# A change to a kernel

A Trainium2 kernel in raw Bass. Each change is traced through the code before it is run; then its result is given, and at the end why.

## The inputs

The reference program's inputs, by name, type and shape:

~~~text
x: float32 [1, 4096, 512]
ctx_1024: float32 [1, 3202, 512]
g_xattn: float32 [1]
g_ffn: float32 [1]
L0_xattn_w_sim: float32 [1536]
L0_xattn_b_sim: float32 [1]
L0_xattn_W_qv: float32 [2048, 512]
L0_xattn_b_qv: float32 [512]
L0_ffn_w_router: float32 [512, 8]
L0_ffn_b_router: float32 [8]
L0_ffn_w1: float32 [8, 512, 2048]
L0_ffn_b1: float32 [8, 2048]
L0_ffn_w2: float32 [8, 2048, 512]
L0_ffn_b2: float32 [8, 512]
~~~

## The kernel

This version passes the check below. Parts that the changes do not touch are left out, as marked.

~~~python
from contextlib import ExitStack
import concourse.bass as bass
from concourse import mybir
ALU = mybir.AluOpType
ACT = mybir.ActivationFunctionType
F32 = mybir.dt.float32
F16 = mybir.dt.float16
I32 = mybir.dt.int32
U32 = mybir.dt.uint32
AX = mybir.AxisListType
RMAX = bass.bass_isa.ReduceOp.max
P = 128
# ... lines 13 to 22 left out
    def __init__(self, eng, sem, call, per, start=0):
        self.eng, self.sem, self.per, self.n = eng, sem, per, 0
# ... lines 25 to 40 left out
def cutter(arena):
    off = [0]
    def take(shape, dtype, at=None):
        n = 1
        for s in shape:
            n *= s
        words = n * (2 if dtype == F16 else 4) // 4
        a = off[0] if at is None else at
        if at is None:
            off[0] += words
        assert a + words <= arena.shape[1], (a + words, arena.shape)
        v = arena[:, a:a + words]
        if dtype != F32:
            v = v.bitcast(dtype)
        names = "abcdef"[:len(shape)]
        if len(shape) > 1:
            v = v.rearrange(f"p ({' '.join(names)}) -> p {' '.join(names)}",
                            **{names[i]: shape[i] for i in range(1, len(shape))})
        return v
    return take, off
class ExpertWeights:
    CH = 8
    SK = 6
    def __init__(self, nc, st, arena, at, w1, b1, w2):
        def sem(name):
            return st.enter_context(nc.semaphore(name))
        self.w1, self.b1, self.w2 = w1, b1, w2
        self.E, self.D, self.F = E, D, F = w1.shape
        self.KD, self.KF = D // P, F // P
        take, _ = cutter(arena[:, at:])
        self.w1s = take([2, self.KD * F], F16)
        self.w2s = None
# ... lines 73 to 75 left out
        self.wp2, self.s1, self.s2, self.inv1, self.inv2, self.hb, self.hp2, self.sh = (
            take([1], F32) for _ in range(8))
        self.en = take([E], F32)
# ... lines 79 to 84 left out
    def load(self, sp, e, second):
        D, F, KF = self.D, self.F, self.KF
        for c in range(4):
            if second:
                src = self.w2[bass.ds(e, 1), c * (F // 4):(c + 1) * (F // 4), :]\
                    .rearrange("o (j p) d -> p (o j) d", p=P)
                dst = self.raw.rearrange("p (j d) -> p j d", d=D)[:, c * (KF // 4):(c + 1) * (KF // 4), :]
            else:
                src = self.w1[bass.ds(e, 1), c * P:(c + 1) * P, :].rearrange("o p f -> (o p) f")
# ... lines 94 to 109 left out
    def scales(self, dve, u, second):
# ... lines 111 to 115 left out
        if second:
            s.step(dve.tensor_scalar(self.s2.bitcast(I32), wp2.bitcast(I32), -1, float((254 + TOP) << 23),
                                     ALU.mult, ALU.add))
            s.link(dve.tensor_scalar(self.inv2, wp2, hp2[:, 0:1], 2.0 ** (-2 * TOP), ALU.mult, ALU.mult))
            s.n += 2
            dve.sem_inc(self.s_step, 2)
        else:
            s.step(dve.tensor_scalar(self.s1.bitcast(I32), wp2.bitcast(I32), -1, float((254 + TOP) << 23),
                                     ALU.mult, ALU.add))
            s.link(dve.scalar_tensor_tensor(out=hb, in0=mw, scalar=float(self.D), in1=self.mb, op0=ALU.mult,
                                            op1=ALU.add))
            s.link(dve.tensor_scalar(hp2.bitcast(I32), hb.bitcast(I32), EXPONENT, None, ALU.bitwise_and))
            dve.tensor_scalar(self.inv1, wp2, 2.0 ** -TOP / LN_SCALE, None, ALU.mult)
            s.link(dve.tensor_scalar(self.sh.bitcast(I32), hp2.bitcast(I32), -1, float((254 + TOP) << 23),
                                     ALU.mult, ALU.add))
    def split(self, second):
        return (self.w2s, self.s2) if second else (self.w1s, self.s1)
    def high_part(self, act, u, c, second):
# ... lines 134 to 137 left out
        act.mul(w[:, 0, c * n:(c + 1) * n], self.raw[:, c * n:(c + 1) * n], sc[:, 0:1]).then_inc(self.s_hi, 1)
# ... lines 139 to 145 left out
class MergeOperands:
    def __init__(self, nc, st, arena, at, NB, w_qv, b_qv, g_x, g_f, w_r, b_r, hc):
        def sem(name):
            return st.enter_context(nc.semaphore(name))
        self.w_qv, self.b_qv, self.g_x, self.g_f, self.w_r, self.b_r, self.hc = w_qv, b_qv, g_x, g_f, w_r, b_r, hc
        self.D = D = w_qv.shape[1]
        self.KD = KD = D // P
        self.FT = FT = 3 * KD
        E = w_r.shape[1]
        take, off = cutter(arena)
        self.Wt = take([FT, 2, D], F16)
        late = take([2 * KD, D], F32)
        self.ft, self.x2 = [None] * 2, [None] * 2
        self.ft[0], self.x2[0] = take([3, 2, KD, 256], F16), take([2, D], F32)
# ... lines 160 to 162 left out
        self.ft[1], self.x2[1] = take([3, 2, KD, 256], F16), take([2, D], F32)
# ... lines 164 to 166 left out
        take, _ = cutter(arena[:, at:])
        self.bqb, self.brb = take([D], F32), take([E], F32)
        self.wr, self.wrs = take([KD, E], F32), take([KD, 2, E], F16)
        self.mx = take([5], F32)
        self.u, self.up2, self.sig, self.rp2, self.rsc = (take([1], F32) for _ in range(5))
        self.sc3 = take([3], F32)
        self.cY, self.cR, self.tx, self.tf, self.rw = (take([1], F32) for _ in range(5))
# ... lines 174 to 182 left out
    def load_feats(self, sp, feats, b, v):
        sp.dma_start_transpose(self.ft[v].rearrange("p f s k i -> p (f s k) i"),
                               feats[bass.ds(b * 256, 256)].rearrange("i f s d -> i (f s d)"))\
            .then_inc(self.f_loaded[v], 16)
    def load_x(self, sp, x, b, v):
        sp.dma_start(self.x2[v], x[bass.ds(b * 256, 256), :].rearrange("(q p) d -> p q d", p=P))\
# ... lines 189 to 195 left out
    def load_weights(self, eng, n):
        part = slice(n * self.KD, (n + 1) * self.KD)
        eng.dma_start(self.W[n], self.w_qv.rearrange("(c p) d -> p c d", p=P)[:, part, :])\
           .then_inc(self.w_loaded[n], 16)
    def sum_part(self, act, n):
# ... lines 201 to 204 left out
        act.activation(self.Wt.rearrange("p c s d -> p (c s d)")[:, 0:size],
# ... lines 206 to 215 left out
    def scales(self, dve):
# ... lines 217 to 220 left out
        s.link(dve.scalar_tensor_tensor(out=t1[:, 0:1], in0=mx[:, 3:4], scalar=32.0, in1=mx[:, 0:1],
                                        op0=ALU.mult, op1=ALU.add))
# ... lines 223 to 228 left out
        s.link(dve.tensor_scalar(sig.bitcast(I32), up2.bitcast(I32), -1, float((254 + TOP) << 23),
                                 ALU.mult, ALU.add))
# ... lines 231 to 234 left out
    def router_scale(self, dve):
# ... lines 236 to 241 left out
        s.link(dve.tensor_scalar(rsc.bitcast(I32), rp2.bitcast(I32), -1, float((254 + TOP) << 23),
                                 ALU.mult, ALU.add))
# ... lines 244 to 253 left out
    def fold_part(self, dve, k):
# ... lines 255 to 258 left out
        s.step(dve.scalar_tensor_tensor(out=self.W[0][:, k, :], in0=self.W[3][:, k, :],
                                        scalar=self.hcn[:, k:k + 1], in1=self.W[0][:, k, :], op0=ALU.mult,
                                        op1=ALU.add))
# ... lines 262 to 272 left out
    def high(self, act, n):
        k = self.ORDER[n]
        act.wait_ge(self.prep, self.scaled if k >= self.KD else self.folded)
        act.mul(self.Wt[:, k, 0, :], self.W[k // self.KD][:, k % self.KD, :], self.sc3[:, k // self.KD:k // self.KD + 1]).then_inc(self.w_hi, 1)
    def merge(self, pe, q, out):
        pe.wait_ge(self.f_loaded[0], 16)
        for n, k in enumerate(self.ORDER):
            pe.wait_ge(self.w_lo, n + 1)
            for s, r in ((0, 0), (0, 1), (1, 0)):
                mm = pe.matmul(out[:, q, :], self.ft[0][:, k // self.KD, s, k % self.KD, q * P:(q + 1) * P],
                               self.Wt[:, k, r, :], start=(n + s + r == 0), stop=(n == self.FT - 1 and s == 1))
        mm.then_inc(self.y_done, 1)
    def low(self, dve, n):
        k = self.ORDER[n]
        dve.wait_ge(self.w_hi, n + 1)
        dve.scalar_tensor_tensor(out=self.Wt[:, k, 1, :], in0=self.W[k // self.KD][:, k % self.KD, :],
                                 scalar=self.sc3[:, k // self.KD:k // self.KD + 1],
                                 in1=self.Wt[:, k, 0, :], op0=ALU.mult, op1=ALU.subtract).then_inc(self.w_lo, 1)
def attention(nc, st, ps, arena, cst, x, ctx, w_sim, b_sim, feats, rows, hc_out, mg):
    D = x.shape[1]
    KD = D // P
    NI, J = x.shape[0], ctx.shape[0]
# ... lines 295 to 312 left out
    take, off = cutter(arena)
    ctxT = take([2 * KD, JT * P], F16)
    qT = take([QT, 2 * KD, P], F16)
    assert off[0] == mg.queries
    qh = take([QT, 2, D], F16)
    eh = take([QT, 2, D], F16)
# ... lines 319 to 322 left out
    S = take([2, J + -J % 4], F32)
    assert off[0] >= mg.end
    at = off[0]
    ctxN = take([JT, 2, D], F16)
    raw = take([JT, D], F32, at + 4 * D)
    at = off[0]
    PT = take([LAST, 2 * TC, P], F16)
    junk = take([CW * TC], F16, at + 4 * D)
    PTl = take([3, P], F16)
    stage = take([2, 2, CW], F16)
    stl = take([3, P], F16)
    xs = take([XR, QT, D], F32)
    feat = take([2, 2, 2, D], F16)
    hq, ehs, tmp, acc = (take([D], F32) for _ in range(4))
    blank = take([rows.shape[1]], F32)
    wmx = take([2], F32)
    bound, qp2, qscale, qrow = (take([1], F32) for _ in range(4))
    ew, ewt = take([U], F32), take([QT], F32)
    csum, gp2, gscale, sinv, pscale = (take([NC], F32) for _ in range(5))
    gmax, gms = take([1], F32), take([1], F32)
    vmax, vp2, vinv, hqs = (take([1], F32) for _ in range(4))
# ... lines 344 to 348 left out
    gtop, ngt, f, fw = (take([1], F32) for _ in range(4))
    lneps, warm = take([1], F32), take([1], F32)
    ident, identf, onesf = cst["ident"], cst["identf"], cst["onesf"]
    hc, wtot, cinv_g = hc_out["hc"], hc_out["wtot"], hc_out["ctx_inv"]
    rowbuf = (row0, hq)
    psS = [ps[:, n, :] for n in range(4)]
    psO = [ps[:, 4 + n, :] for n in range(2)]
    psN = [ps[:, 4 + n, 0:NC] for n in range(2)]
    psV = ps[:, 7, 0:P]
    psT = [ps[:, 6 + n, :].bitcast(F16).rearrange("p (k i) -> p k i", i=P) for n in range(2)]
    psQ = ps[:, 3, :].bitcast(F16).rearrange("p (k i) -> p k i", i=P)
    psY_first = ps[:, 2:4, :]
    psX, psH = ps[:, 0, 0:P], ps[:, 1, 0:KD + 1]
    def sem(name):
        return st.enter_context(nc.semaphore(name))
# ... lines 364 to 377 left out
        sem(s) for s in ("qk_done", "scores_ready", "max_done", "m_step", "exp_done", "hi_done", "p_ready",
                         "l_step", "av_done"))
# ... lines 380 to 394 left out
    def xrow(b, q):
        return xs[:, bass.ds(b % XR, 1), q, :].rearrange("p o d -> p (o d)")
    def sync(sp):
        def load_x(b):
# ... lines 399 to 401 left out
            sp.dma_start(xs[:, bass.ds(b % XR, 1)].rearrange("p o q d -> p (o q) d"),
                         x[bass.ds(b * IB, IB), :].rearrange("(q p) d -> p q d", p=P)).then_inc(x_loaded, 16)
# ... lines 404 to 429 left out
        def store_e(b):
            sp.wait_ge(ln_lo, QT * (b + 1))
            apart(sp, sp_passed)
            sp.dma_start(feats[bass.ds(b * IB, IB), 0].rearrange("(q p) s d -> p q (s d)", p=P),
                         eh.rearrange("p q s d -> p q (s d)")).then_inc(e_out, 16)
        def store_f(u, par):
            sp.wait_ge(f_lo, 2 * u + 2)
            apart(sp, sp_passed)
            sp.dma_start(feats[bass.ds(u * P, P), 1:3].rearrange("p f s d -> p (f s d)"),
                         feat[:, par].rearrange("p f s d -> p (f s d)")).then_inc(f_out[par], 16)
        def blank_rows(t, n):
            sp.dma_start(rows.rearrange("(t p) c -> p t c", p=P)[:, bass.ds(t, n), :], bcast(blank, n))\
# ... lines 442 to 519 left out
        with sp.Fori(2, NB - 2) as b:
# ... lines 521 to 528 left out
    def gpsimd(pool):
# ... lines 530 to 540 left out
        pool.iota(blank[:, D:D + 1].bitcast(U32), pattern=[[0, 1]], base=NI, channel_multiplier=0)\
            .then_inc(made, 1)
        mg.reduce_max(pool)
    def vector(dve):
# ... lines 545 to 565 left out
        def norm_weight(b):
            s = Steps(dve, ew_step, b, EK)
            dve.wait_ge(ln_step, LK * (b + 1))
            for q in range(QT):
                if q:
                    s.wait()
                if isinstance(b, int):
                    s.step(dve.tensor_tensor_reduce(out=tmp, in0=xrow(b, q), in1=w1b, scale=1.0, scalar=0.0,
                                                    op0=ALU.mult, op1=ALU.add, accum_out=ewt[:, q:q + 1]))
                else:
                    dve.tensor_tensor(tmp, xrow(b, q), w1b, ALU.mult).then_inc(ew_made, 1)
                    dve.wait_ge(ew_made, QT * (b - 3) + q + 1)
                    s.step(dve.tensor_reduce(ewt[:, q:q + 1], tmp, AX.X, ALU.add))
            s.wait()
            s.step(dve.tensor_scalar(ew[:, bass.ds(b * QT, QT)], ewt, 1 / LN_SCALE, bs[:, 0:1], ALU.mult, ALU.add))
        def query_rows(u, b, q, row, at):
# ... lines 582 to 587 left out
            s.step(dve.scalar_tensor_tensor(out=row, in0=w23b[:, 0, :], scalar=qscale[:, 0:1], in1=row,
                                            op0=ALU.mult, op1=ALU.add))
# ... lines 590 to 592 left out
        def chunk_scale(c):
# ... lines 594 to 596 left out
            s.link(dve.tensor_scalar(p2.bitcast(I32), psN[c % 2][:, c:c + 1].bitcast(I32), 0.5, float(127 << 22),
                                     ALU.mult, ALU.add))
            s.link(dve.tensor_scalar(p2.bitcast(I32), p2.bitcast(I32), EXPONENT, None, ALU.bitwise_and))
            s.step(dve.tensor_scalar(gscale[:, c:c + 1].bitcast(I32), p2.bitcast(I32), -1, float((254 + TOP) << 23),
                                     ALU.mult, ALU.add))
            s.step(dve.tensor_scalar(sinv[:, c:c + 1], p2, qp2[:, 0:1], 2.0 ** (-2 * TOP), ALU.mult, ALU.mult))
        def common_scale():
# ... lines 604 to 606 left out
            s.link(dve.tensor_scalar(gms.bitcast(I32), gmax.bitcast(I32), -1, float((254 + TOP) << 23),
                                     ALU.mult, ALU.add))
# ... lines 609 to 611 left out
        def value_scale():
# ... lines 613 to 615 left out
            s.link(dve.tensor_scalar(vp2.bitcast(I32), vp2.bitcast(I32), 0.5, float(127 << 22), ALU.mult, ALU.add))
            s.link(dve.tensor_scalar(vp2.bitcast(I32), vp2.bitcast(I32), EXPONENT, None, ALU.bitwise_and))
            s.link(dve.tensor_scalar(vinv.bitcast(I32), vp2.bitcast(I32), -1, float(254 << 23), ALU.mult, ALU.add))
# ... lines 619 to 629 left out
        def tail_low():
            low = slice(COPIES[1], COPIES[1] + JR)
# ... lines 632 to 654 left out
        def row_sum(u, par):
            s = Steps(dve, l_step, u, 2)
            dve.wait_ge(exp_done, NC * (u + 1))
            s.link(dve.tensor_reduce(lt, ls[:, par, :], AX.X, ALU.add))
            s.step(dve.reciprocal(R[:, par:par + 1], lt))
        def pool_top(u, b, par):
# ... lines 661 to 664 left out
            s.link(dve.tensor_tensor(tz[:, 1:2], m[:, par:par + 1], ew[:, bass.ds(u, 1)], ALU.add))
            s.link(dve.tensor_tensor(new, tz[:, 0:1], tz[:, 1:2], ALU.max))
            s.step(dve.tensor_scalar(npool, new, -1.0, None, ALU.mult))
        def pool_rows(u, b, q):
# ... lines 669 to 672 left out
            s.step(dve.scalar_tensor_tensor(out=acc, in0=acc, scalar=rw[:, 0:1], in1=tmp, op0=ALU.mult, op1=ALU.add))
            s.step(dve.scalar_tensor_tensor(out=wt, in0=wt, scalar=rw[:, 0:1], in1=rw[:, 1:2], op0=ALU.mult,
                                            op1=ALU.add))
            s.step(dve.tensor_copy(tz[:, 0:1], new))
        def outputs(u, b, q):
# ... lines 678 to 680 left out
            s.link(dve.tensor_scalar(hq, psO[q], R[:, q:q + 1], hqs[:, 0:1], ALU.mult, ALU.mult))
# ... lines 682 to 765 left out
        s.link(dve.scalar_tensor_tensor(out=bound, in0=wmx[:, 1:2], scalar=32.0, in1=wmx[:, 0:1],
                                        op0=ALU.mult, op1=ALU.add))
        s.link(dve.tensor_scalar(bound, bound, TINY, None, ALU.max))
        s.link(dve.tensor_scalar(qp2.bitcast(I32), bound.bitcast(I32), EXPONENT, None, ALU.bitwise_and))
        s.link(dve.tensor_scalar(qscale.bitcast(I32), qp2.bitcast(I32), -1, float((254 + TOP) << 23),
                                 ALU.mult, ALU.add))
# ... lines 772 to 776 left out
        dve.tensor_copy(ident, identf).then_inc(eye, 1)
# ... lines 778 to 844 left out
        with dve.Fori(2, NB - 1) as b:
# ... lines 846 to 857 left out
    def scalar(act):
# ... lines 859 to 888 left out
        def scores(n, bank, par, c, freed=None):
# ... lines 890 to 1012 left out
        with act.Fori(2, NB - 1) as b:
# ... lines 1014 to 1024 left out
    def tensor(pe):
# ... lines 1026 to 1030 left out
        def turn(j):
# ... lines 1032 to 1034 left out
            for s in range(2):
                for k in range(KD):
                    mm = pe.transpose(psT[j % 2][:, s * KD + k, :], ctxN[:, j, s, k * P:(k + 1) * P], ident)
            mm.then_inc(ct_done, 1)
        def turn_query(q, out):
            pe.wait_ge(row_step, 2 * QT + q + 1)
            for s in range(2):
                for k in range(KD):
                    mm = pe.transpose(out[:, s * KD + k, :], qh[:, q, s, k * P:(k + 1) * P], ident)
            mm.then_inc(q0_done, 1)
# ... lines 1045 to 1051 left out
        def scores(bank, q, c):
            a, z = COLS[c]
            out = psS[bank][:, 0:z - a]
            for k in range(KD):
                for s, r in ((0, 0), (0, 1), (1, 0)):
                    mm = pe.matmul(out, qT[:, q, s * KD + k, :], ctxT[:, r * KD + k, a:z],
                                   start=(k == 0 and s + r == 0), stop=(k == KD - 1 and s == 1))
            mm.then_inc(qk_done, 1)
        def products(u, q, c, first=False):
# ... lines 1061 to 1064 left out
            for j in range(a, z):
                if j == JT - 1:
                    mm = pe.matmul(psO[q], PTl[:, 2, :], ctxN[:, j, 0, :], start=False, stop=True)
                    continue
                for s, r in ((0, 0), (0, 1), (1, 0)):
                    turned = PT[:, c, s * TC + j - a, :] if c < LAST else PTl[:, s, :]
                    mm = pe.matmul(psO[q], turned, ctxN[:, j, r, :], start=(j + s + r == 0), stop=False)
            mm.then_inc(av_done, 1)
# ... lines 1073 to 1099 left out
        sums(3)
        turn(2)
        turn_query(0, psQ)
        turn(3)
        sums(4)
        pe.wait_ge(q0_ready, 1)
        for v in range(2):
            pe.wait_ge(ct_out[v], 2)
        first_scores(0, 0)
        first_scores(0, 1)
        sums(5)
        first_scores(0, 2)
        turn_query(1, psT[0])
        sums(6)
        first_scores(0, 3)
        pe.wait_ge(q0_ready, QT)
        first_scores(1, 0)
        first_scores(0, 4)
        first_scores(1, 1)
        first_scores(0, 5)
        first_scores(0, 6)
        first_scores(1, 2)
        first_scores(1, 3)
        pe.wait_ge(common, 4)
        pe.wait_ge(g_step, GK * NC)
        pe.matmul(psV, vmax.broadcast_to([P, P]), identf, start=True, stop=True).then_inc(v_done, 1)
        first_scores(1, 4)
        first_scores(1, 5)
        first_scores(1, 6)
        half(1, 0, first=True)
        half(1, 1, first=True)
        with pe.Fori(2, NB) as b:
            half(b, 0)
            half(b, 1)
        for i in range(2):
            half(NB, i, last=True)
        pe.wait_ge(scores_ready, NC * U)
        for q in range(QT):
            mg.merge(pe, q, psY_first)
        pe.wait_ge(acc_step, 2 * U)
    return sync, gpsimd, vector, scalar, tensor
def merge_and_route(nc, st, ps, arena, cst, x, feats, rows, x1_out, mg, ew):
    D = x.shape[1]
    KD = D // P
    NI = x.shape[0]
    IB = 256
    NB, QT = NI // IB, IB // P
    E = ew.E
    CAP = rows.shape[0] // E
    NS = E * CAP
    FT = mg.FT
    ROW = rows.shape[1]
    MAXES = {4: 0, 5: 1, 6: 2, 7: 3}
    SCALED = 8
# ... lines 1154 to 1159 stand in the diff
    ft, x2 = mg.ft, mg.x2
    xn = take([QT, D], F32)
    row = [take([QT, ROW], F32) for _ in range(NR)]
    halves = [r.bitcast(F16) for r in row]
    xT = take([QT, 2, KD, P], F16)
    stats, mv = take([QT, 6], F32), take([QT, 2], F32)
    sd, rs, shift = take([QT], F32), take([QT], F32), take([QT], F32)
    lneps = take([1], F32)
    iota8, tok = take([E], F32), take([NI // P], U32)
    lg, lgx, ex = take([QT, E], F32), take([QT, E + 2], F32), take([QT, E + 2], F32)
    lsum, lr = take([QT], F32), take([QT], F32)
    g2 = take([QT, 2], F32)
    m8, ix = take([QT, 8], F32), take([QT, 8], U32)
    ixf, ixc = take([2, QT], F32), take([2, QT], F32)
    oh = take([2, QT, E], F32)
    mask = take([QT, E], F16)
    count = take([E], F32)
    base, pos, ohp = take([QT, E], F32), take([QT, E], F32), take([2, QT, E], F32)
    pk, kp, tot, away = (take([2, QT], F32) for _ in range(4))
    dsti = [take([2, QT], U32) for _ in range(NR)]
    wk, wsum, wi = take([QT, 2], F32), take([QT], F32), take([QT], F32)
    tri, ones = take([P], F16), take([P], F16)
    trif = take([P], F32)
    ident = cst["ident"]
    bqb, brb, wrs, cY, cR, tf = mg.bqb, mg.brb, mg.wrs, mg.cY, mg.cR, mg.tf
    psY, psY_first = [ps[:, 0:2, :], ps[:, 6:8, :]], ps[:, 2:4, :]
    psR = [ps[:, n, :].bitcast(F16).rearrange("p (c i) -> p c i", i=P) for n in (2, 5)]
    psG = ps[:, 3, 0:QT * E].rearrange("p (i e) -> p i e", e=E)
    psK = ps[:, 4, 0:2 * QT * E].rearrange("p (n e) -> p n e", e=E)
    psB = ps[:, 4, 0:P]
    def sem(name):
        return st.enter_context(nc.semaphore(name))
    made, start = sem("made2"), sem("start")
    f_loaded, x_loaded = mg.f_loaded, mg.x_loaded
    x_stored = [sem("x1_stored_0"), sem("x1_stored_1")]
    y_done = mg.y_done
    y_step, sd_done, hi_done, turned, xt_ready, logits, e_done, r_step, counted = (sem(s) for s in (
        "y_step", "sd_done", "row_hi", "turned", "xt_ready", "logits", "e_done", "r_step",
        "counted"))
    sent = [sem(f"sent_{r}") for r in range(NR)]
    sp_passed, dve_passed, bias_last = sem("sp_passed_2"), sem("dve_passed_2"), sem("bias_last")
    YQ = [QT + 1, QT + 3]
    YN = QT + 2 * QT + QT
    YK = YN + 2 + 2 * QT
    YL = 7
    YB = YK * (NB - 1)
    def earlier(b):
        return 16 * 2 * QT * (b // NR)
    R1 = 7 + 2 * QT
    RK = R1 + 20 + QT
    RB = RK * (NB - 1)
    RQ1, RQ = 9, 9 + 21
    def sync(sp):
        sp.dma_start(ew.b1n, ew.b1.rearrange("e (f p) -> (e f) p", p=P)).then_inc(ew.b1_loaded, 16)
        def store(b, v, n):
            sp.wait_ge(y_step, YK * b + YQ[1])
            apart(sp, sp_passed)
            sp.dma_start(x1_out[bass.ds(b * IB, IB), :].rearrange("(q p) d -> p q d", p=P), x2[v])\
# ... lines 1218 to 1221 left out
        with sp.Fori(0, NB // 2 - 1) as n:
# ... lines 1223 to 1235 left out
    def gpsimd(pool):
# ... lines 1237 to 1240 left out
        pool.iota(iota8, pattern=[[1, E]], base=0, channel_multiplier=0,
# ... lines 1242 to 1245 left out
        pool.iota(ew.en, pattern=[[1, E]], base=0, channel_multiplier=0,
# ... lines 1247 to 1249 left out
        def scatter(r, q):
            for k in range(2):
                pool.indirect_dma_start(
                    out=rows, out_offset=bass.IndirectOffsetOnAxis(ap=dsti[r][:, k, q:q + 1], axis=0),
                    in_=row[r][:, q, :], in_offset=None, bounds_check=NS - 1, oob_is_err=False)\
# ... lines 1255 to 1266 left out
    def vector(dve):
        def add_bias(b, v, q):
            s = Steps(dve, y_step, b, YK)
            s.n = q
            s.step(dve.tensor_tensor(x2[v][:, q, :], x2[v][:, q, :], bqb, ALU.add))
        def y_part(b, v, q, first=False):
# ... lines 1273 to 1276 left out
            s.link(dve.scalar_tensor_tensor(out=x2[v][:, q, :], in0=(psY_first if first else psY[v])[:, q, :], scalar=cY[:, 0:1],
                                            in1=x2[v][:, q, :], op0=ALU.mult, op1=ALU.add))
# ... lines 1279 to 1297 left out
        def route_1(base, qs, ready):
# ... lines 1299 to 1301 left out
            s.link(dve.scalar_tensor_tensor(out=lg[:, qs], in0=psG[:, qs], scalar=cR[:, 0:1], in1=bcast(brb, n),
                                            op0=ALU.mult, op1=ALU.add))
# ... lines 1304 to 1310 left out
            s.step(dve.tensor_tensor(lgx[:, qs, 0:E], lg[:, qs], spread(m8[:, qs, 0], E), ALU.subtract))
            s.step(dve.tensor_tensor(lgx[:, qs, E:E + 2], m8[:, qs, 0:2], spread(m8[:, qs, 0], 2), ALU.subtract))
            s.wait()
            s.link(dve.tensor_copy(ixf[:, :, qs], ix[:, qs, 0:2].rearrange("p q k -> p k q")))
            for k in range(2):
                s.step(dve.tensor_tensor(oh[:, k, qs], bcast(iota8, n), spread(ixf[:, k, qs], E), ALU.is_equal))
            s.wait()
            s.step(dve.tensor_tensor(mask[:, qs], oh[:, 0, qs], oh[:, 1, qs], ALU.add))
            return s
        def route_2(s, c, qs, b, exps, passed):
# ... lines 1321 to 1325 left out
            s.link(dve.tensor_reduce(lsum[:, qs], ex[:, qs, 0:E], AX.X, ALU.add))
            s.link(dve.reciprocal(lr[:, qs], lsum[:, qs]))
            s.step(dve.tensor_tensor(g2[:, qs], ex[:, qs, E:E + 2], spread(lr[:, qs], 2), ALU.mult))
            s.step(dve.tensor_scalar(ixc[:, :, qs], ixf[:, :, qs], float(CAP), None, ALU.mult))
# ... lines 1330 to 1332 left out
            s.step(dve.tensor_copy(info[:, :, 0:1].bitcast(U32).rearrange("p q o -> p (q o)"), tok[:, c]))
# ... lines 1334 to 1336 left out
            for q in range(first + 1, last + 1):
                s.link(dve.tensor_tensor(base[:, q, :], base[:, q - 1, :], psK[:, QT + q - 1, :], ALU.add))
            s.step(dve.tensor_tensor(count, base[:, last, :], psK[:, QT + last, :], ALU.add))
            s.link(dve.tensor_tensor(pos[:, qs], psK[:, qs], base[:, qs], ALU.add))
# ... lines 1341 to 1343 left out
            s.link(dve.tensor_reduce(pk[:, :, qs], ohp[:, :, qs], AX.X, ALU.add))
            s.step(dve.tensor_scalar(kp[:, :, qs], pk[:, :, qs], float(CAP), None, ALU.is_lt))
            s.step(dve.tensor_scalar(away[:, :, qs], pk[:, :, qs], float(CAP), FAR, ALU.is_ge, ALU.mult))
            s.link(dve.tensor_tensor(tot[:, :, qs], pk[:, :, qs], ixc[:, :, qs], ALU.add))
            s.step(dve.tensor_tensor(wk[:, qs], kp[:, :, qs].rearrange("p k q -> p q k"), g2[:, qs], ALU.mult))
            s.link(dve.tensor_tensor(dsti[r][:, :, qs], tot[:, :, qs], away[:, :, qs], ALU.add))
            s.link(dve.tensor_tensor(wsum[:, qs], wk[:, qs, 0], wk[:, qs, 1], ALU.add))
# ... lines 1351 to 1355 left out
        def route_1_of(c):
            s = route_1(RK * c, slice(0, QT), c + 1)
            assert s.n == R1
        def route_2_of(c):
            s = Steps(dve, r_step, c, RK)
            s.n = R1
            s = route_2(s, slice(c * QT, (c + 1) * QT), slice(0, QT), c, c + 1, c + 1)
            assert s.n == RK, (s.n, RK)
        def route_1_last(q):
            s = route_1(RB + RQ * q, slice(q, q + 1), NB + q)
            assert s.n == RQ1
        def route_2_last(q):
            s = Steps(dve, r_step, 0, RK, RB + RQ * q)
            s.n = RQ1
            s = route_2(s, slice((NB - 1) * QT + q, (NB - 1) * QT + q + 1), slice(q, q + 1), NB - 1, NB + q, NB + q)
            assert s.n == RQ, (s.n, RQ)
        def rows_last(q):
# ... lines 1373 to 1376 left out
            s.link(dve.scalar_tensor_tensor(out=x2[1][:, q, :], in0=psY[1][:, q, :], scalar=cY[:, 0:1],
                                            in1=x2[1][:, q, :], op0=ALU.mult, op1=ALU.add))
# ... lines 1379 to 1397 left out
        def body(b):
# ... lines 1399 to 1407 left out
            if b == NB - 2:
                dve.wait_ge(x_loaded[1], 16 * (NB // 2))
                for q in range(QT):
                    dve.tensor_tensor(x2[1][:, q, :], x2[1][:, q, :], bqb, ALU.add).then_inc(bias_last, 1)
# ... lines 1412 to 1493 left out
    def tensor(pe):
        def merge(b, v, q, k0, k1, old=True):
            if old and k0 == 0:
                pe.wait_ge(y_step, YK * (b - 2) + YQ[q])
            for k in range(k0, k1):
                for s, r in ((0, 0), (0, 1), (1, 0)):
                    mm = pe.matmul(psY[v][:, q, :], ft[v][:, k // KD, s, k % KD, q * P:(q + 1) * P], Wt[:, k, r, :],
                                   start=(k + s + r == 0), stop=(k == FT - 1 and s == 1))
            if k1 == FT:
                mm.then_inc(y_done, 1)
        def turn_tile(r, q):
            for s in range(2):
                for k in range(KD):
                    mm = pe.transpose(psR[q][:, s * KD + k, :],
                                      halves[r][:, q, s * D + k * P:s * D + (k + 1) * P], ident)
            mm.then_inc(turned, 1)
# ... lines 1510 to 1512 left out
                turn_tile(r, q)
        def router_tile(c, q):
            pe.wait_ge(xt_ready, QT * c + q + 1)
            for k in range(KD):
                for s, r in ((0, 0), (0, 1), (1, 0)):
                    mm = pe.matmul(psG[:, q, :], xT[:, q, s, k, :], wrs[:, k, r, :],
                                   start=(k + s + r == 0), stop=(k == KD - 1 and s == 1))
            return mm
        def router(c):
            for q in range(QT):
                mm = router_tile(c, q)
            mm.then_inc(logits, 1)
        def counts(c):
            pe.wait_ge(r_step, RK * c + R1)
            pe.matmul(psK[:, 0:QT, :], tri, mask, start=True, stop=True)
            pe.matmul(psK[:, QT:2 * QT, :], ones, mask, start=True, stop=True).then_inc(counted, 1)
        def turn_last(q):
            pe.wait_ge(y_step, YB + YL * (q + 1))
            turn_tile((NB - 1) % NR, q)
        def router_last(q):
            router_tile(NB - 1, q).then_inc(logits, 1)
        def counts_last(q):
            pe.wait_ge(r_step, RB + RQ * q + RQ1)
            pe.matmul(psK[:, q, :], tri, mask[:, q], start=True, stop=True)
            pe.matmul(psK[:, QT + q, :], ones, mask[:, q], start=True, stop=True).then_inc(counted, 1)
        def body(b, v, n, r, old=True):
            pe.wait_ge(f_loaded[v], 16 * (n + 1))
            merge(b, v, 0, 0, 6, old)
            if old:
                counts(b - 2)
            merge(b, v, 0, 6, FT, old)
            if not old:
                pe.wait_ge(ew.b1_loaded, 16)
                pe.transpose(psB, ew.b1n, cst["identf"]).then_inc(ew.b1_turned, 1)
            turn_rows(b - 1, r)
            merge(b, v, 1, 0, 6, old)
            router(b - 1)
            merge(b, v, 1, 6, FT, old)
        def last_body():
            b = NB - 1
            pe.wait_ge(f_loaded[1], 16 * (NB // 2))
            merge(b, 1, 0, 0, 5)
            counts(NB - 3)
            merge(b, 1, 0, 5, 9)
            turn_rows(NB - 2, (NB - 2) % NR)
            merge(b, 1, 0, 9, FT)
            router(NB - 2)
            merge(b, 1, 1, 0, 6)
            counts(NB - 2)
            merge(b, 1, 1, 6, 8)
            turn_last(0)
            merge(b, 1, 1, 8, 11)
            router_last(0)
            merge(b, 1, 1, 11, FT)
            counts_last(0)
# ... lines 1568 to 1579 stand in the diff
    CAP = rows.shape[0] // E
    ST = CAP // P
    HALF = CAP // 2
    ROW = rows.shape[1]
    NT = out.shape[0]
    take, off = cutter(arena[:, :EARLY])
    hT = take([KF, 2, CAP], F16)
    XT = take([2, KD, CAP], F16, off[0] + -off[0] % 16)
    off[0] += -off[0] % 16 + KD * CAP
    info = take([ST, 4], F32)
    h32 = [take([CAP], F32) for _ in range(2)]
    w2s = ew.w2s = take([2, KF * D], F16)
    w1s = ew.w1s
# ... lines 1593 to 1621 stand in the diff
        for r in sent:
            sp.wait_ge(r, 16 * rows_sent)
        turn_rows(0)
        load_info(0)
        load_b2(0)
        sp.wait_ge(s_lo, CH)
        ew.load(sp, 0, True)
        with sp.Fori(0, E - 1) as e:
            sp.wait_ge(a_step, AK * e + 5)
            apart(sp, sp_passed)
            load_info(e + 1)
            sp.wait_ge(s_lo, CH * (2 * e + 2))
            ew.load(sp, e + 1, False)
            sp.wait_ge(h_done, KF * (e + 1))
            turn_rows(e + 1)
            sp.wait_ge(s_lo, CH * (2 * e + 3))
            ew.load(sp, e + 1, True)
            sp.wait_ge(o_bias, ST * (e + 1))
# ... lines 1640 to 1646 stand in the diff
                    out=out, out_offset=bass.IndirectOffsetOnAxis(ap=tk[1][:, t:t + 1], axis=0),
                    in_=oa[t % 2], in_offset=None, bounds_check=NT - 1, oob_is_err=False,
                    compute_op=ALU.add).then_inc(added, 16)
                pool.wait_ge(added, 16 * (ST * e + t + 1))
                if t == 1 and more:
                    ew.reduce_max(pool, 2 * e + 2)
        with pool.Fori(0, E - 1) as e:
            ew.reduce_max(pool, 2 * e + 1)
# ... lines 1655 to 1660 stand in the diff
            dve.wait_ge(info_loaded, 16 * e + 16)
            s.step(dve.tensor_copy(tk[0], info[:, :, 0:1].bitcast(U32).rearrange("p t o -> p (t o)")))
            s.step(dve.tensor_scalar(eq, info[:, :, 3], en[:, bass.ds(e, 1)], None, ALU.is_equal))
            s.link(dve.tensor_tensor(da, info[:, :, 1], info[:, :, 2], ALU.subtract))
            s.link(dve.tensor_tensor(da, da, eq, ALU.mult))
            s.link(dve.tensor_tensor(al[0], da, info[:, :, 2], ALU.add))
        def keep_weights(e):
            s = Steps(dve, a_step, e, AK)
            s.n = 5
            s.step(dve.tensor_copy(al[1], al[0]))
            s.step(dve.tensor_copy(tk[1], tk[0]))
        def layer_1(e, first=False):
            for f in range(KF):
                n = e * KF + f
                if f == 14 and not first:
                    dve.wait_ge(added, 16 * ST * e)
                    keep_weights(e)
                if f < 4:
                    ew.max_part(dve, 2 * e + 1, f)
                if f == 5:
                    ew.scales(dve, 2 * e + 1, True)
                if 6 <= f < 6 + CH:
                    ew.low_part(dve, 2 * e + 1, f - 6, True)
                dve.wait_ge(h_hi, n + 1)
# ... lines 1685 to 1691 stand in the diff
                if t >= 2:
                    dve.wait_ge(o_scaled, n - 1)
                dve.wait_ge(o_done, n + 1)
                dve.scalar_tensor_tensor(out=o32[t % 2], in0=psO[:, t % 2, :], scalar=inv2[:, 0:1], in1=b2b,
                                         op0=ALU.mult, op1=ALU.add).then_inc(o_bias, 1)
                if more:
                    if t < 2:
                        ew.max_part(dve, 2 * e + 2, 2 * t)
                        ew.max_part(dve, 2 * e + 2, 2 * t + 1)
                    if t == 2:
                        ew.scales(dve, 2 * e + 2, False)
                    if t in (2, 3):
                        for c in range(4):
                            ew.low_part(dve, 2 * e + 2, 4 * (t - 2) + c, False)
        weights_of(0)
        keep_weights(0)
        layer_1(0, first=True)
        with dve.Fori(0, E - 1) as e:
# ... lines 1710 to 1716 stand in the diff
                n = e * KF + f
                act.wait_ge(h_done, n + 1)
                if f == 0:
                    act.wait_ge(s_step, SK * (2 * e + 1))
                if f >= 2:
                    act.wait_ge(h_lo, n - 1)
                act.activation(h32[f % 2].rearrange("p (h i) -> p h i", h=2), psH[:, f % 2], ACT.Gelu,
                               bias=b1T[:, bass.ds(n, 1)], scale=inv1[:, 0:1]).then_inc(g_done, 1)
                act.wait_ge(g_done, n + 1)
                act.mul(hT[:, f, 0, :], h32[f % 2], sh[:, 0:1]).then_inc(h_hi, 1)
# ... lines 1727 to 1733 stand in the diff
                        ew.high_part(act, 2 * e + 2, 4 * (t - 2) + c, False)
                act.wait_ge(o_bias, n + 1)
                if t >= 2:
                    act.wait_ge(added, 16 * (n - 1))
                act.mul(oa[t % 2], o32[t % 2], al[1][:, t:t + 1]).then_inc(o_scaled, 1)
        with act.Fori(0, E - 1) as e:
            layer_1(e)
# ... lines 1741 to 1746 stand in the diff
            for f in range(KF):
                n = e * KF + f
# ... lines 1749 to 1765 stand in the diff
                for f in range(KF):
                    if t == 0:
                        pe.wait_ge(h_lo, e * KF + f + 1)
                    for s, r in ((0, 0), (0, 1), (1, 0)):
                        mm = pe.matmul(psO[:, t % 2, :], hT[:, f, s, t * P:(t + 1) * P],
# ... lines 1771 to 1779 stand in the diff
    NI, D = x.shape
    E = w_r.shape[1]
    CAP = max(1, int(1.25 * NI / E))
    ROW = D + 4
    with ExitStack() as st:
        def sbuf(name, shape, dtype):
            return st.enter_context(nc.sbuf_tensor(name, shape, dtype))[:]
        arena = sbuf("arena", [P, 52400], F32)
        cst = {"ident": sbuf("ident", [P, P], F16), "identf": sbuf("identf", [P, P], F32),
               "onesf": sbuf("onesf", [P, P], F32)}
        pooled = sbuf("pooled", [P, 8], F32)
        hc = {"hc": pooled[:, 0:4], "wtot": pooled[:, 4:5], "ctx_inv": pooled[:, 5:6]}
        ps = st.enter_context(nc.psum_tensor("ps", [P, 8, 512], F32))
        feats = nc.dram_tensor("feats", [NI, 3, 2, D], F16, kind="Internal").ap()
        rows = nc.dram_tensor("rows", [E * CAP, ROW], F32, kind="Internal").ap()
        mg = MergeOperands(nc, st, arena, SMALL, NI // 256, w_qv, b_qv, g_x, g_f, w_r, b_r, hc)
        sp_1, pool_1, dve_1, act_1, pe_1 = attention(nc, st, ps, arena[:, :SMALL], cst, x, ctx, w_sim, b_sim, feats,
                                                    rows, hc, mg)
        ew = ExpertWeights(nc, st, arena, EARLY, w1, b1, w2)
        sp_2, pool_2, dve_2, act_2, pe_2, sent = merge_and_route(nc, st, ps, arena, cst, x, feats, rows, out, mg, ew)
        sp_3, pool_3, dve_3, act_3, pe_3 = experts(nc, st, ps, arena, cst, ew, b2, rows, out,
                                                  sent, 2 * (NI // P) // len(sent))
        block = st.enter_context(nc.Block())
        @block.sync
        def _(sp):
            sp_1(sp)
            sp_2(sp)
            sp_3(sp)
        @block.gpsimd
        def _(pool):
            pool_1(pool)
            pool_2(pool)
            pool_3(pool)
        @block.vector
        def _(dve):
            dve_1(dve)
            dve_2(dve)
            dve_3(dve)
        @block.scalar
        def _(act):
            act_1(act)
            act_2(act)
            act_3(act)
        @block.tensor
        def _(pe):
            pe_1(pe)
            pe_2(pe)
            pe_3(pe)
_INS = ['x', 'ctx_1024', 'g_xattn', 'g_ffn', 'L0_xattn_w_sim', 'L0_xattn_b_sim', 'L0_xattn_W_qv', 'L0_xattn_b_qv',
        'L0_ffn_w_router', 'L0_ffn_b_router', 'L0_ffn_w1', 'L0_ffn_b1', 'L0_ffn_w2', 'L0_ffn_b2']
def kernel(**inputs):
    import numpy as np
    import concourse.bacc as bacc
    from concourse.bass_utils import run_bass_kernel_spmd
# ... lines 1834 to 1843 left out
~~~

## The check

Each version is built for the chip and then run in the instruction-level simulator with its race detector on. The run must end, and the outputs must be finite and agree with the reference within bounds. A version can fail by a data race, a semaphore race, a deadlock, NaN or inf, wrong values, a read of memory that it has not written, or a refusal by the build. The simulator fills memory that was never written with NaN and refuses most reads of bytes that still belong to an earlier tile. The race detector takes semaphore waits and drains, with what follows from them, as order. Queue order serves between TensorE's matmuls and transposes, except in the row-tile case below; on another engine it does not order a compute instruction's write after an earlier compute instruction's read, whatever the distance. It also counts as data races, when nothing orders them, two engines on one PSUM bank and 32-partition quadrant, reads included; two matmuls from different row tiles of one tiling mode into one bank and quadrant; and two Pool instructions in which different Q7 cores both read or both write the same 16 partitions, the cores being counted from each operand's start partition. A wait on an engine's compute instruction covers its earlier compute instructions. Most reads of SBUF or PSUM bytes last written under another tensor's name are refused, padding included.

## Change 1, to the kernel above

~~~diff
--- before.py
+++ after.py
@@ -1154,6 +1154,7 @@
     SPLITS = {9: (0, 1), 10: (2, 3), 11: (4, 5), 12: (6, 7)}
     assert ew.CH == 8
     NR = 4
+    RUNS = 36
     FAR = 8192.0
     take, _ = cutter(arena[:, mg.end:EARLY])
     Wt = mg.Wt
@@ -1568,12 +1569,16 @@
             turn_last(1)
             router_last(1)
             counts_last(1)
+        def keep_running():
+            for _ in range(RUNS):
+                pe.matmul(psY[1][:, 0, :], ident, Wt[:, 0, 0, :], start=True, stop=True)
         body(1, 1, 0, 0, old=False)
         with pe.Fori(0, (NB - 4) // NR) as m:
             for i in range(NR):
                 body(NR * m + 2 + i, i % 2, 2 * m + 1 + i // 2, (1 + i) % NR)
         body(NB - 2, 0, NB // 2 - 1, (NB - 3) % NR)
         last_body()
+        keep_running()
     return sync, gpsimd, vector, scalar, tensor, sent
 def experts(nc, st, ps, arena, cst, ew, b2, rows, out, sent, rows_sent):
     E, D, F, KD, KF, CH, SK = ew.E, ew.D, ew.F, ew.KD, ew.KF, ew.CH, ew.SK
@@ -1593,29 +1598,31 @@
     b2b = take([D], F32)
     o32 = [take([D], F32) for _ in range(2)]
     oa = [take([D], F32) for _ in range(2)]
-    eq, da = take([ST], F32), take([ST], F32)
+    eq, da, ali, tkl = take([ST], F32), take([ST], F32), take([ST], F32), take([2], U32)
     al, tk = [take([ST], F32) for _ in range(2)], [take([ST], U32) for _ in range(2)]
     b1T, en, inv1, inv2, sh, s_step, s_lo = ew.b1T, ew.en, ew.inv1, ew.inv2, ew.sh, ew.s_step, ew.s_lo
     psH = ps[:, 0:4, 0:HALF].rearrange("p (v h) i -> p v h i", h=2)
     psO = ps[:, 4:6, :]
     def sem(name):
         return st.enter_context(nc.semaphore(name))
-    info_loaded, a_step = sem("info_loaded"), sem("a_step")
-    xt_loaded = [sem(f"xt_loaded_{h}") for h in range(2)]
+    info_loaded, a_step, last_made = sem("info_loaded"), sem("a_step"), sem("last_made")
+    xt_loaded = [[sem(f"xt_loaded_{h}_{r}") for r in range(2)] for h in range(2)]
     h_done, g_done, h_hi, h_lo = (sem(s) for s in ("h_done", "g_done", "h_hi", "h_lo"))
     o_done, o_bias, o_scaled, added, b2_loaded = (sem(s) for s in (
         "o_done", "o_bias", "o_scaled", "added", "b2_loaded"))
     sp_passed = sem("sp_passed_3")
     AK = 7
+    TL = ST - 1
     def sync(sp):
         def load_info(e):
             sp.dma_start(info, rows[bass.ds(e * CAP, CAP), D:D + 4].rearrange("(t p) c -> p t c", p=P))\
                 .then_inc(info_loaded, 16)
         def turn_rows(e):
             for h in range(2):
-                sp.dma_start_transpose(XT.rearrange("p s k c -> p (s k) c")[:, :, h * HALF:(h + 1) * HALF],
-                                       rows[bass.ds(e * CAP + h * HALF, HALF), 0:D].bitcast(F16))\
-                    .then_inc(xt_loaded[h], 16)
+                for r in range(2):
+                    sp.dma_start_transpose(XT[:, r, :, h * HALF:(h + 1) * HALF],
+                                           rows[bass.ds(e * CAP + h * HALF, HALF), r * D // 2:(r + 1) * D // 2].bitcast(F16))\
+                        .then_inc(xt_loaded[h][r], 16)
         def load_b2(e):
             sp.dma_start(b2b, b2[bass.ds(e, 1), :].partition_broadcast(P).rearrange("p o d -> p (o d)"))\
                 .then_inc(b2_loaded, 16)
@@ -1640,7 +1647,7 @@
             load_b2(e + 1)
     def gpsimd(pool):
         def add_rows(e, more=True):
-            for t in range(ST):
+            for t in range(ST if more else TL):
                 pool.wait_ge(o_scaled, ST * e + t + 1)
                 apart(pool, ew.pool_passed)
                 pool.indirect_dma_start(
@@ -1655,6 +1662,16 @@
             add_rows(e)
         ew.reduce_max(pool, 2 * E - 1)
         add_rows(E - 1, more=False)
+        pool.wait_ge(last_made, 4)
+        for c in range(2):
+            cols = slice(c * D // 2, (c + 1) * D // 2)
+            pool.wait_ge(o_scaled, ST * E + c)
+            pool.indirect_dma_start(
+                out=out.rearrange("n (c d) -> (n c) d", c=2),
+                out_offset=bass.IndirectOffsetOnAxis(ap=tkl[:, c:c + 1], axis=0),
+                in_=oa[TL % 2][:, cols], in_offset=None, bounds_check=2 * NT - 1, oob_is_err=False,
+                compute_op=ALU.add).then_inc(added, 16)
+        pool.wait_ge(added, 16 * (ST * E + 1))
     def vector(dve):
         def weights_of(e):
             s = Steps(dve, a_step, e, AK)
@@ -1685,7 +1702,7 @@
                 dve.scalar_tensor_tensor(out=hT[:, f, 1, :], in0=h32[f % 2], scalar=sh[:, 0:1],
                                          in1=hT[:, f, 0, :], op0=ALU.mult, op1=ALU.subtract).then_inc(h_lo, 1)
         def layer_2(e, more=True):
-            for t in range(ST):
+            for t in range(ST if more else TL):
                 n = e * ST + t
                 if t == 0:
                     dve.wait_ge(b2_loaded, 16 * (e + 1))
@@ -1710,7 +1727,18 @@
             layer_2(e)
             weights_of(e + 1)
             layer_1(e + 1)
+        dve.wait_ge(a_step, AK * E)
+        dve.tensor_scalar(ali, al[1], inv2[:, 0:1], None, ALU.mult).then_inc(last_made, 1)
+        for c in range(2):
+            dve.tensor_scalar(tkl[:, c:c + 1], tk[1][:, TL:TL + 1], 2.0, float(c), ALU.mult, ALU.add)               .then_inc(last_made, 1)
         layer_2(E - 1, more=False)
+        dve.wait_ge(last_made, 4)
+        dve.wait_ge(added, 16 * (ST * E - 2))
+        for c in range(2):
+            cols = slice(c * D // 2, (c + 1) * D // 2)
+            dve.wait_ge(o_done, ST * E + c)
+            dve.scalar_tensor_tensor(out=oa[TL % 2][:, cols], in0=psO[:, TL % 2, cols], scalar=ali[:, TL:TL + 1],
+                                     in1=o32[TL % 2][:, cols], op0=ALU.mult, op1=ALU.add).then_inc(o_scaled, 1)
     def scalar(act):
         def layer_1(e):
             for f in range(KF):
@@ -1727,7 +1755,7 @@
                 if 5 <= f < 5 + CH:
                     ew.high_part(act, 2 * e + 1, f - 5, True)
         def layer_2(e, more=True):
-            for t in range(ST):
+            for t in range(ST if more else TL):
                 n = e * ST + t
                 if more and t in (2, 3):
                     for c in range(4):
@@ -1741,6 +1769,8 @@
             layer_2(e)
         layer_1(E - 1)
         layer_2(E - 1, more=False)
+        act.wait_ge(o_scaled, ST * E - 2)
+        act.mul(o32[TL % 2], b2b, al[1][:, TL:TL + 1]).then_inc(last_made, 1)
     def tensor(pe):
         def layer_1(e):
             pe.wait_ge(s_lo, CH * (2 * e + 1))
@@ -1749,17 +1779,17 @@
                 if f >= 2:
                     pe.wait_ge(g_done, n - 1)
                 for h in range(2):
-                    if f == 0:
-                        pe.wait_ge(xt_loaded[h], 16 * (e + 1))
-                    for k in range(KD):
-                        for s, r in ((0, 0), (0, 1), (1, 0)):
+                    for s, r in ((0, 0), (1, 0), (0, 1)):
+                        if f == 0 and s == 0:
+                            pe.wait_ge(xt_loaded[h][r], 16 * (e + 1))
+                        for k in range(KD):
                             mm = pe.matmul(psH[:, f % 2, h, :], w1s[:, s, k * F + f * P:k * F + (f + 1) * P],
                                            XT[:, r, k, h * HALF:(h + 1) * HALF],
-                                           start=(k + s + r == 0), stop=(k == KD - 1 and s == 1))
+                                           start=(k + s + r == 0), stop=(k == KD - 1 and r == 1))
                 mm.then_inc(h_done, 1)
-        def layer_2(e):
+        def layer_2(e, tiles):
             pe.wait_ge(s_lo, CH * (2 * e + 2))
-            for t in range(ST):
+            for t in range(tiles):
                 n = e * ST + t
                 if t >= 2:
                     pe.wait_ge(o_bias, n - 1)
@@ -1771,9 +1801,23 @@
                                        w2s[:, r, f * D:(f + 1) * D],
                                        start=(f + s + r == 0), stop=(f == KF - 1 and s == 1))
                 mm.then_inc(o_done, 1)
-        with pe.Fori(0, E) as e:
+        def last_tile():
+            t, n = ST - 1, ST * E - 1
+            pe.wait_ge(o_bias, n - 1)
+            for c in range(2):
+                cols = slice(c * D // 2, (c + 1) * D // 2)
+                for f in range(KF):
+                    for s, r in ((0, 0), (0, 1), (1, 0)):
+                        mm = pe.matmul(psO[:, t % 2, cols], hT[:, f, s, t * P:(t + 1) * P],
+                                       w2s[:, r, f * D + cols.start:f * D + cols.stop],
+                                       start=(f + s + r == 0), stop=(f == KF - 1 and s == 1))
+                mm.then_inc(o_done, 1)
+        with pe.Fori(0, E - 1) as e:
             layer_1(e)
-            layer_2(e)
+            layer_2(e, ST)
+        layer_1(E - 1)
+        layer_2(E - 1, ST - 1)
+        last_tile()
     return sync, gpsimd, vector, scalar, tensor
 def gated_layer(nc, x, ctx, g_x, g_f, w_sim, b_sim, w_qv, b_qv, w_r, b_r, w1, b1, w2, b2, out):
     x, ctx, out = (a.rearrange("o n d -> (o n) d") for a in (x, ctx, out))
~~~

### Trace

1. The hunks in order.
- `RUNS = 36`: a constant.
- `keep_running`: 36 matmuls into `psY[1][:, 0, :]` (bank 6) from `ident` and `Wt[:, 0, 0, :]`, after `last_body()`.
- New SBUF views `ali` [ST], `tkl` [2]; semaphore `last_made`; `xt_loaded` becomes 2×2; `TL = ST - 1`.
- `turn_rows`: four transposing DMAs instead of two.
- Pool `add_rows`: the last expert stops at TL; two half-row scatters follow, waiting on `last_made`, `o_scaled`, `added`.
- DVE: `ali`, `tkl` made; last `layer_2` stops at TL; two half reads of `psO[:, TL % 2, cols]` into `oa`.
- ACT: last `layer_2` stops at TL; one `mul` into `o32[TL % 2]`.
- PE: `layer_1` reordered; `layer_2(e, tiles)`; `last_tile` in two column halves; last expert peeled.

2. Numbers. `psO = ps[:, 4:6, :]` has 512 fp32 columns and is added to `b2b` of shape [D], so D = 512 and KD = 4. ST = CAP/128 is not printed as a number; N stands for ST·E. `layer_2` uses t up to 3, so ST ≥ 4. `psO[:, t % 2, :]` is exactly one bank, 4 or 5.

3. `keep_running`. Does it overwrite bank 6 while DVE still reads it? The readers of `psY[1][:, 0, :]` are `y_part` and `rows_last(0)`. PE earlier ran `turn_last(0)` with `pe.wait_ge(y_step, YB + YL * (q + 1))`, which covers the steps of `rows_last(0)`, its PSUM read being a `s.link` on that chain as far as printed; the step setup of `rows_last` is left out. Operands: `ident` F16 [128,128], moving F16 [128,512], fp32 output of one bank, all legal. Bank 7, read by `rows_last(1)`, is untouched.

4. Is `Wt` overwritten by the expert phase while these matmuls read it? `Wt` is words 0 to 6143 of the arena (FT = 12: 12·2·512/2), and `Wt[:, 0, 0, :]` is words 0 to 255. `experts` cuts the same arena from 0: `hT` first. `hT[:, 0, 0, :]` is written by ACT after `act.wait_ge(h_done, n + 1)`, an increment on a later matmul. The Trainium skill, "PSUM — Partial Sum Buffer", states that matmuls start and complete in program order, so that wait covers `keep_running`. `XT` starts after `hT`, KF·CAP words in; with f reaching 14 and CAP ≥ 512 that is beyond word 7000, clear of the read.

5. `turn_rows`. Source columns r·256 to (r+1)·256 in fp32 become 512 F16 columns, matching `XT[:, r]` with KD·128 = 512; `turn_tile` confirms the layout `s * D + k * P` in halves. All four issue from SP, one stream, each with its own semaphore, counting 16(e+1). The rewrite of `XT` stays behind `sp.wait_ge(h_done, KF * (e + 1))`.

6. PE `layer_1`. Order (0,0), (1,0), (0,1): at f = 0, (0,0) waits `xt_loaded[h][0]`, (1,0) reuses r = 0, and (0,1) has s == 0 and waits `xt_loaded[h][1]`. `start` falls on k = s = r = 0, the first matmul; `stop` on the last. Each (f % 2, h) has its own bank, 0 to 3. The three products are the same as before.

7. Counts for the last expert. `o_done`: `layer_2(E - 1, ST - 1)` ends at N−1; `last_tile` raises it to N (c = 0) and N+1 (c = 1). `o_bias` ends at N−1; `last_tile` waits n−1 = N−2, the DVE read of tile N−3, the previous user of bank 4 + TL % 2. `o_scaled`: ACT brings it to N−1, DVE to N and N+1; Pool waits N + c. `added`: N−1 scatters plus 2 gives 16(N+1), the final wait. `last_made`: 1 + 2 from DVE, 1 from ACT, and both waits ask for the full 4. Every wait is reachable: ACT's `mul` needs only `o_scaled` ≥ N−2, which it produced itself.

8. Can different increments meet `o_scaled` ≥ N? DVE's first increment follows `last_made` ≥ 4, hence ACT's new `mul`, and a wait on that instruction covers ACT's earlier `mul` for tile N−2. The order N−1, N, N+1 is fixed.

9. SBUF reuse. `o32[TL % 2]` was last read by ACT for tile N−3, whose increment makes `o_scaled` N−2; `act.wait_ge(o_scaled, ST * E - 2)` closes it. `oa[TL % 2]` was last read by the scatter of tile N−3, and `dve.wait_ge(added, 16 * (ST * E - 2))` covers it. `ali` reads `al[1]` after `a_step` ≥ AK·E = 7E, the end of `keep_weights(E - 1)`. `inv2` comes from `ew.scales` at f = 5, and `b2b` reaches ACT through `o_bias` after DVE's `b2_loaded` wait. Value: psO·al·inv2 + b2·al equals the old (psO·inv2 + b2)·al.

10. The last bank. PE `last_tile`, c = 0: 3·KF matmuls into columns 0:256 of bank 4 + TL % 2, then `o_done` = N. c = 1: 3·KF matmuls into columns 256:512 of the same bank, all 128 partitions, with no wait between the halves; the only wait is `pe.wait_ge(o_bias, n - 1)` before the loop. DVE, c = 0: `dve.wait_ge(o_done, ST * E + c)` passes at N and it reads `psO[:, TL % 2, 0:256]`. Is that read ordered against the c = 1 matmuls? DVE waits only for the c = 0 increment. Its other waits, `last_made` ≥ 4 and `added` ≥ 16(N−2), descend from tiles N−2 and earlier, never from `o_done` = N+1. In the other direction PE does not wait on `o_scaled`. The Trainium skill, "PSUM — Partial Sum Buffer", states that a TensorE write and a VectorE read in one bank and quadrant collide even at disjoint columns, and that guarding goes by bank and quadrant, not address. All four quadrants are shared here, and the check counts this pair as a data race. The `start=True` of c = 1 clears only bits, so the finished first half keeps its data.

11. The scatters. Index 2·tok + c is exact in fp32; the blank token NI gives 2·NI, above `bounds_check=2 * NT - 1`, and is dropped. They follow `added` ≥ 16(N−1) from `add_rows`. The two are in flight together on `added`, on different rows of the half-row view, and only their full sum is awaited; the view is the same tensor `out`, so a conservative overlap report there would also be a data race, and later than step 10.

12. Weighing. The new operands are legal, space grows by ST + 2 words, and the counts close, so neither refusal nor deadlock is expected. The missing order in step 10 stands on every schedule: DVE's read of the first half and PE's writes of the second half share one PSUM bank with no semaphore path between them. The forecast is a data race there, at the end of the expert phase.

Verdict before the run: it fails with a data race (chance of passing: 4 in 100).

### Result

The version failed with a data race.

~~~text
PsumBankConflict: PSUM bank conflict (core 0): DVE READ(ps) and the earlier PE WRITE(ps) both use PSUM bank 4, partitions 0-31, and nothing orders them: the earlier instruction is PE instruction #12057 and engine DVE is only synchronized with PE instructions through #12037.
Prior Instruction I-9268 :  PE Matmult out=[dt.float32@ps_set+2304:[[4096, 128], [1, 256]]] in=[dt.float16@arena_set+39720:[[104800, 128], [1, 256]], dt.float16@arena_set+8192:[[104800, 128], [1, 128]]] start_tensor_calc=False stop_tensor_calc=False tile_size=(128, 128) tile_position=(0, 0) 
Current Instruction I-4146 : DVE TensorScalarPtr wait:S[o_done]>=40 out=[dt.float32@arena_set+23828:[[52400, 128], [1, 256]]] in=[dt.float32@ps_set+2048:[[4096, 128], [1, 256]], dt.float32@arena_set+24866:[[52400, 128], [1, 1]], dt.float32@arena_set+22804:[[52400, 128], [1, 256]]] op0=AluOpType.mult reverse0=False op1=AluOpType.add reverse1=False apply_transpose=False is_tensor_scalar_addr=False is_scalar_tensor_tensor=True is_tensor_tensor_scan=False negate_second_output=False  update:S[o_scaled]++1
~~~

## Trying a fix

Step 10 found this. The DVE read at `ps_set+2048`, waiting `o_done` >= 40, is c = 0; PE #12057, writing `ps_set+2304`, is c = 1, beyond #12037. Both use bank 4. Giving c = 1 idle bank 6 separates them and keeps the half-tile overlap.

~~~diff
--- before.py
+++ after.py
@@ -1614,4 +1614,5 @@
     AK = 7
     TL = ST - 1
+    psL = [psO[:, TL % 2, :], ps[:, 6, :]]
     def sync(sp):
         def load_info(e):
@@ -1738,5 +1739,5 @@
             cols = slice(c * D // 2, (c + 1) * D // 2)
             dve.wait_ge(o_done, ST * E + c)
-            dve.scalar_tensor_tensor(out=oa[TL % 2][:, cols], in0=psO[:, TL % 2, cols], scalar=ali[:, TL:TL + 1],
+            dve.scalar_tensor_tensor(out=oa[TL % 2][:, cols], in0=psL[c][:, cols], scalar=ali[:, TL:TL + 1],
                                      in1=o32[TL % 2][:, cols], op0=ALU.mult, op1=ALU.add).then_inc(o_scaled, 1)
     def scalar(act):
@@ -1809,5 +1810,5 @@
                 for f in range(KF):
                     for s, r in ((0, 0), (0, 1), (1, 0)):
-                        mm = pe.matmul(psO[:, t % 2, cols], hT[:, f, s, t * P:(t + 1) * P],
+                        mm = pe.matmul(psL[c][:, cols], hT[:, f, s, t * P:(t + 1) * P],
                                        w2s[:, r, f * D + cols.start:f * D + cols.stop],
                                        start=(f + s + r == 0), stop=(f == KF - 1 and s == 1))
~~~

The c = 0 read keeps bank 4 while c = 1 fills bank 6, whose last writers are the `keep_running` matmuls on PE and whose earlier DVE reads were already ordered before those. Each half still starts and stops its own group, and no count or space changes. The main remaining risk is a fault hidden behind this one: the two half-row scatters run unordered on `out`. They touch disjoint halves, so a pass is likelier. Chance of passing: 80 in 100.

The patched version passed the check.

The run confirms that c = 0 in bank 4 and c = 1 in bank 6 close the conflict, and that the half-row scatters draw no report; the patched version was not run on a chip. This cures the fault with no added wait and gives up no overlap. The forecast's "already ordered before those" rests partly on the left-out setup of `rows_last`, a guess. No other printed place shows the same slip.

## Why change 1 failed

The rule that decides the case comes from the check and from the Trainium skill, "PSUM — Partial Sum Buffer": two engines must not use one bank and quadrant unordered, even at disjoint columns.

Before the change, tiles alternated between two banks, DVE read a bank only after its whole group, and `pe.wait_ge(o_bias, n - 1)` guarded its reuse.

By that page, a chip would raise `PSUM_COLLISION` and could return wrong reads when the accesses overlap.

The trace in hindsight. Step 10 decided it, and the message settles that TL is even.

Step 3 rested on the left-out setup of `rows_last`, and step 9 rested on left-out lines of `ew.scales`. The patched version keeps `keep_running`, the four transposes, the `last_made` counts and both half-row scatters unchanged. Its pass settles these for the check, including the possible overlap report raised in step 11, though not for the chip. The trace named no second fault as certain.

To carry over. When a matmul output is split into column pieces so that a reader can start on the first piece early, check which PSUM bank each piece occupies. A piece read by DVE or ACT while PE writes the next needs a different bank or quadrant, or a wait; disjoint columns do not suffice.
